# A change to a kernel

A Trainium2 kernel in Tile. Each change is traced through the code before it is run; then its result is given, and at the end why.

## The inputs

From the reference program:

~~~python
kernel_name = 'mk_macaron_d2_jaxref_r8_69f16f'
~~~

The reference program's inputs, by name, type and shape:

~~~text
L0_attn_x: float32 [16, 256, 128]
L0_attn_w_qkv: float32 [384, 128]
L0_attn_w_proj: float32 [128, 128]
L0_ffn_W_r: float32 [128, 128]
L0_ffn_W_k: float32 [128, 128]
L0_ffn_W_v: float32 [128, 128]
L0_ffn_mu_r: float32 [128]
L0_ffn_mu_k: float32 [128]
L1_attn_Wq: float32 [128, 128]
L1_attn_bq: float32 [128]
L1_attn_Wk: float32 [128, 128]
L1_attn_Wv: float32 [128, 128]
L1_attn_bv: float32 [128]
L1_attn_Wo: float32 [128, 128]
L1_attn_bo: float32 [128]
L1_attn_lna_w: float32 [128]
L1_attn_lnb_w: float32 [128]
L1_attn_lnc_w: float32 [8]
L1_attn_lnd_w: float32 [8]
L1_attn_lq_w: float32 [8, 8]
L1_attn_lq_b: float32 [8]
L1_attn_lk_w: float32 [8, 8]
L1_attn_lk_b: float32 [8]
L1_attn_lv_w: float32 [8, 8]
L1_attn_lv_b: float32 [8]
L1_attn_threshold: float32 []
L1_attn_temp_base: float32 []
L1_attn_factor: float32 []
L1_ffn_Wr: float32 [128, 8]
L1_ffn_br: float32 [8]
L1_ffn_W1: float32 [8, 128, 256]
L1_ffn_b1: float32 [8, 256]
L1_ffn_W2: float32 [8, 256, 128]
L1_ffn_b2: float32 [8, 128]
~~~

## The kernel

This version passes the check below. Parts that the changes do not touch are left out, as marked.

~~~python
from contextlib import ExitStack
import numpy as np
import concourse.bass as bass
import concourse.tile as tile
from concourse import mybir
from concourse._compat import with_exitstack
from concourse.masks import make_causal_mask, make_identity
F32 = mybir.dt.float32
BF16 = mybir.dt.bfloat16
AF = mybir.ActivationFunctionType
ALU = mybir.AluOpType
AX = mybir.AxisListType
PSUM = bass.MemoryType.PSUM
P = 128
B, T, C = 16, 256, 128
NT = B * T // P
TPB = T // P
NBLK = NT // 4
H, HD = 16, 8
NG, GH = 4, 4
VW = HD + 1
NE, FF = 8, 256
NFC = FF // P
LN_EPS = 1e-5
NEG = -1e30
MATS = ["rT", "kT", "vT", "a0vT", "projT", "qT1", "kT1", "vT1", "oT1", "lqT", "lkT", "lvT"]
ROWS = ["bq", "bo", "lnc", "lnd", "lqb", "lkb", "lvb"]
COLS = ["mu_r", "mu_k", "lna", "lnb", "bv"]
@with_exitstack
def macaron_kernel(
# ... lines 31 to 39 left out
    wr_in: bass.AP,
    w1_in: bass.AP,
    b1_in: bass.AP,
    w2_in: bass.AP,
    b2_in: bass.AP,
    out: bass.AP,
):
    nc = tc.nc
    V, S, G, PE = nc.vector, nc.scalar, nc.gpsimd, nc.tensor
    keep = ctx.enter_context(tc.tile_pool(name="keep", bufs=1))
    ps = ctx.enter_context(tc.tile_pool(name="ps", bufs=2, space=PSUM))
    def kept(name, shape, dt=F32):
        return keep.tile(shape, dt, tag=name, name=name)
    def bank(tag, name):
        return ps.tile([P, 512], F32, tag=tag, name=name)
    x = kept("x", [P, NT, C])
    x_src = x_in.rearrange("b (t p) c -> p (b t) c", p=P)
    out_dst = out.rearrange("b (t p) c -> p (b t) c", p=P)
    mats = kept("mats", [P, len(MATS), P])
    cols = kept("cols", [P, len(COLS)])
    nc.scalar.dma_start(cols, cols_in)
    for n in range(NBLK):
        nc.sync.dma_start(x[:, 4 * n : 4 * n + 4, :], x_src[:, 4 * n : 4 * n + 4, :])
    nc.scalar.dma_start(mats[:, 0:3, :], mats_in[:, 0:3, :])
    nc.scalar.dma_start(mats[:, 3:, :], mats_in[:, 3:, :])
    qkpad = kept("qkpad", [P, 2, NG, P])
    nc.scalar.dma_start(qkpad, qkpad_in)
    rows = kept("rows", [P, len(ROWS), P])
    nc.gpsimd.dma_start(rows.rearrange("p r c -> p (r c)"), rows_in.partition_broadcast(P))
    br = kept("br", [P, NE])
    nc.gpsimd.dma_start(br, br_in.partition_broadcast(P))
    scal = kept("scal", [P, 3])
    nc.gpsimd.dma_start(scal, scal_in.partition_broadcast(P))
    wr = kept("wr", [P, NE])
    nc.gpsimd.dma_start(wr, wr_in)
    b1 = kept("b1", [P, NE, NFC])
    nc.gpsimd.dma_start(b1, b1_in)
    b2 = kept("b2", [NE, C])
    nc.gpsimd.dma_start(b2, b2_in)
    w1 = kept("w1", [P, NE, FF])
    nc.sync.dma_start(w1, w1_in.rearrange("e h f -> h e f"))
    w2 = kept("w2", [P, NE, NFC, C])
    for e in range(NE):
        nc.sync.dma_start(w2[:, e], w2_in[e].rearrange("(c p) h -> p c h", p=P))
    mat = {n: mats[:, i, :] for i, n in enumerate(MATS)}
    row = {n: rows[:, i, :] for i, n in enumerate(ROWS)}
    col = {n: cols[:, i : i + 1] for i, n in enumerate(COLS)}
    ident = kept("ident", [P, P])
    make_identity(nc, ident)
    ident_b = kept("ident_b", [P, P], BF16)
    make_identity(nc, ident_b)
    causal_b = kept("causal_b", [P, P], BF16)
    make_causal_mask(nc, causal_b, mask_val=NEG)
    ones = kept("ones", [P, P])
    G.memset(ones, 1.0)
# ... lines 95 to 97 left out
    G.memset(m100, -100.0)
    pos = kept("pos", [P, TPB])
    G.iota(pos, pattern=[[P, TPB]], base=0, channel_multiplier=1, allow_small_or_imprecise_dtypes=True)
    first = kept("first", [P, NE])
    G.iota(first, pattern=[[-1, NE]], base=NE, channel_multiplier=0, allow_small_or_imprecise_dtypes=True)
    vpad = [kept(f"vpad{i}", [P, TPB, H, 32]) for i in range(2)]
    for a in vpad:
        G.memset(a, 0.0)
        G.memset(a[:, :, :, HD:VW], 1.0)
    big = [kept(f"big{i}", [P, NT, C]) for i in range(5)]
    def norm_stats(pool):
        mv = pool.tile([P, NT, 2], F32, tag="mv", name="mv", bufs=1)
        for t in range(NT):
            st = pool.tile([P, 6], F32, tag="st", name="st", bufs=4)
            V.bn_stats(st, x[:, t, :])
            V.bn_aggr(mv[:, t, :], st)
        rstd = pool.tile([P, NT], F32, tag="rstd", name="rstd", bufs=1)
        S.activation(rstd, mv[:, :, 1], AF.Sqrt, bias=eps[:, 0:1])
        V.reciprocal(rstd, rstd)
        return mv, rstd
    def norm_transposed(pool, stats, t0, n):
        mv, rstd = stats
        xh = pool.tile([P, n, C], F32, tag="xh", name="xh")
        pt = bank("m", "xh_t")
        for i in range(n):
            t = t0 + i
            V.tensor_scalar(
                xh[:, i, :], x[:, t, :], mv[:, t, 0:1], rstd[:, t : t + 1], ALU.subtract, ALU.mult
            )
            PE.transpose(pt[:, i * P : (i + 1) * P], xh[:, i, :], ident)
        return pt
    def ffn0(name):
        with tc.tile_pool(name=name, bufs=2) as wk:
            stats = norm_stats(wk)
            for n in range(NBLK):
                pt = norm_transposed(wk, stats, 4 * n, 4)
                xT = wk.tile([P, 2, T + 1], F32, tag="xT", name="xT")
                G.memset(xT[:, :, 0:1], 0.0)
                S.copy(xT[:, :, 1:], pt.rearrange("p (b t) -> p b t", b=2))
                d = wk.tile([P, 2, T], F32, tag="d", name="d")
                G.tensor_tensor(d, xT[:, :, 1:], xT[:, :, 0:T], ALU.subtract)
                xr = wk.tile([P, 2, T], F32, tag="xr", name="xr")
                xk = wk.tile([P, 2, T], F32, tag="xk", name="xk")
                V.scalar_tensor_tensor(xk, d, col["mu_k"], xT[:, :, 0:T], ALU.mult, ALU.add)
                V.scalar_tensor_tensor(xr, d, col["mu_r"], xT[:, :, 0:T], ALU.mult, ALU.add)
                xr = xr.rearrange("p b t -> p (b t)")
                xk = xk.rearrange("p b t -> p (b t)")
                pk = bank("s", "pk")
                PE.matmul(pk, mat["kT"], xk, start=True, stop=True)
                kr = wk.tile([P, 512], F32, tag="kr", name="kr")
                S.activation(kr, pk, AF.Relu)
                ka = wk.tile([P, 512], F32, tag="ka", name="ka")
                G.tensor_tensor(ka, kr, kr, ALU.mult)
                pr = bank("u", "pr")
                for i in range(4):
                    c = slice(i * P, (i + 1) * P)
                    PE.matmul(pr[:, c], xr[:, c], mat["rT"], start=True, stop=True)
                sg = wk.tile([P, 512], F32, tag="sg", name="sg")
                S.activation(sg, pr, AF.Sigmoid)
                pv = bank("pt", "pv")
                for i in range(4):
                    c = slice(i * P, (i + 1) * P)
                    PE.matmul(pv[:, c], ka[:, c], mat["vT"], start=True, stop=True)
                rv = wk.tile([P, 512], F32, tag="rv", name="rv")
                V.tensor_tensor(rv, pv, sg, ALU.mult)
                xb = x[:, 4 * n : 4 * n + 4, :].rearrange("p t c -> p (t c)")
                V.scalar_tensor_tensor(xb, rv, 0.5, xb, ALU.mult, ALU.add)
    def pipelined(items, stages, lags):
        for i in range(len(items) + lags[-1]):
            for stage, lag in zip(stages, lags):
                if 0 <= i - lag < len(items):
                    stage(items[i - lag])
    def head_out(u, h):
        g, r = (h // GH) % 2, 32 * (h % GH)
        return u[r : r + 32, g * T : (g + 1) * T]
    def turned_back(us):
        pm = bank("m", "u_t")
        for g in range(2):
            for t in range(TPB):
                o = (t * 2 + g) * P
                PE.transpose(pm[:, o : o + P], us[:, g * T + t * P : g * T + (t + 1) * P], ident)
        return pm.rearrange("p (t h w) -> p t h w", t=TPB, w=32)
    def attn0():
        with tc.tile_pool(name="attn0", bufs=2) as wk:
            stats = norm_stats(wk)
            seq, head = {}, {}
            def prepare(b):
                pt = norm_transposed(wk, stats, TPB * b, TPB)
                xT = wk.tile([P, T], F32, tag="xT", name="xT")
                S.copy(xT, pt[:, :T])
                qT = wk.tile([P, NG, T], F32, tag="qT", name="qT")
                kT = wk.tile([P, NG, T], F32, tag="kT", name="kT")
                for w, dst in ((0, qT), (1, kT)):
                    for g in range(0, NG, 2):
                        pq = bank("m", "pq")
                        for i in range(2):
                            PE.matmul(
                                pq[:, i * T : (i + 1) * T], qkpad[:, w, g + i, :], xT, start=True, stop=True
                            )
                        d = dst[:, g : g + 2, :].rearrange("p g t -> p (g t)")
                        if w == 0:
                            S.mul(d, pq, HD**-0.5)
                        else:
                            V.tensor_copy(d, pq)
                pv = bank("m", "pv0")
                for t in range(TPB):
                    c = slice(t * P, (t + 1) * P)
                    PE.matmul(pv[:, c], xT[:, c], mat["a0vT"], start=True, stop=True)
                va = vpad[b % 2]
                V.tensor_copy(
                    va[:, :, :, 0:HD], pv[:, :T].rearrange("p (t h d) -> p t h d", t=TPB, h=H)
                )
                W = H * VW
                v0, v1 = va[:, 0, :, 0:VW], va[:, 1, :, 0:VW]
                psum = bank("m", "psum_v")
                PE.matmul(psum[:, 0:W], ones, v1, start=True, stop=True)
                PE.matmul(psum[:, W : 2 * W], ones, v0, start=True, stop=False)
                PE.matmul(psum[:, W : 2 * W], ones, v1, start=False, stop=True)
                vs = wk.tile([P, 2, H, VW], F32, tag="vs", name="vs")
                S.copy(vs.rearrange("p k h d -> p (k h d)"), psum[:, : 2 * W])
                negm = wk.tile([P, H, TPB], F32, tag="negm", name="negm")
                seq[b] = {"qT": qT, "kT": kT, "va": va, "vs": vs, "negm": negm}
            def scores(item):
                b, h = item
                if b == 0 and h == 0:
                    prepare(0)
                if h == 8 and b + 1 < B:
                    prepare(b + 1)
                if h == 7 and b > 0:
                    finish(b - 1)
                qT, kT, negm = seq[b]["qT"], seq[b]["kT"], seq[b]["negm"]
                g, r = h // GH, 32 * (h % GH)
                rr = slice(r, r + HD)
                s = bank("s", "s0")
                PE.matmul(s[:, 0:P], qT[rr, g, 0:P], kT[rr, g, 0:P], start=True, stop=False)
                PE.matmul(s[:, 0:P], ident_b, causal_b, start=False, stop=True)
                PE.matmul(s[:, P : 3 * P], qT[rr, g, P:T], kT[rr, g, :], start=True, stop=False)
                PE.matmul(s[:, 2 * P : 3 * P], ident_b, causal_b, start=False, stop=True)
                e = wk.tile([P, 3 * P], F32, tag="e", name="e", bufs=3)
                V.tensor_scalar(e, s[:, : 3 * P], -100.0, 100.0, ALU.max, ALU.min)
                V.tensor_reduce(negm[:, h, 0:1], e[:, 0:P], AX.X, ALU.max, negate=True)
                V.tensor_reduce(negm[:, h, 1:2], e[:, P : 3 * P], AX.X, ALU.max, negate=True)
                S.activation(e[:, 0:P], e[:, 0:P], AF.Exp, bias=negm[:, h, 0:1])
                S.activation(e[:, P : 3 * P], e[:, P : 3 * P], AF.Exp, bias=negm[:, h, 1:2])
                head[item] = e
            def turn(item):
                e = head[item]
                pt = bank("pt", "pt0")
                for i in range(3):
                    c = slice(i * P, (i + 1) * P)
                    PE.transpose(pt[:, c], e[:, c], ident)
                eT = wk.tile([P, 3 * P], F32, tag="eT", name="eT", bufs=3)
                S.copy(eT, pt[:, : 3 * P])
                head[item] = eT
            def weigh(item):
                b, h = item
                eT = head.pop(item)
                va = seq[b]["va"]
                if h % 8 == 0:
                    seq[b]["u"] = bank("u", "u0")
                u = head_out(seq[b]["u"], h)
                PE.matmul(u, va[:, 0, h, :], eT[:, 0:T], start=True, stop=False)
                PE.matmul(u[:, P:T], va[:, 1, h, :], eT[:, T:], start=False, stop=True)
                if h % 8 == 7:
                    us = wk.tile([P, 512], F32, tag="us", name="us")
                    V.tensor_copy(us, seq[b]["u"])
                    seq[b]["us"] = us
            def gather(item):
                b, h = item
                if h % 8 < 7:
                    return
                q = seq[b]
                u = turned_back(q["us"])
                hs = slice(h - 7, h + 1)
                if h == 7:
                    q["uf"] = wk.tile([P, TPB, H, VW], F32, tag="uf", name="uf")
                    q["em"] = wk.tile([P, H], F32, tag="em", name="em")
                uf = q["uf"]
                S.activation(q["em"][:, hs], q["negm"][:, hs, 0], AF.Exp, bias=m100[:, 0:1])
                V.tensor_tensor(
                    uf[:, 0, hs], q["vs"][:, 0, hs], q["em"][:, hs].unsqueeze(2).to_broadcast([P, 8, VW]), ALU.mult
                )
                V.tensor_tensor(uf[:, 0, hs], u[:, 0, :, 0:VW], uf[:, 0, hs], ALU.add)
                V.tensor_copy(uf[:, 1, hs], u[:, 1, :, 0:VW])
                if h == H - 1:
                    combine(b)
            def combine(b):
                vs, uf = seq[b]["vs"], seq[b]["uf"]
                full = [P, H, VW]
                r = wk.tile([P, TPB, H], F32, tag="r", name="r")
                V.tensor_scalar(r, uf[:, :, :, HD], 1e-6, None, ALU.add)
                V.reciprocal(r, r)
                for t in range(TPB):
                    G.tensor_tensor(uf[:, t], uf[:, t], r[:, t].unsqueeze(2).to_broadcast(full), ALU.mult)
                    V.scalar_tensor_tensor(
                        uf[:, t].rearrange("p h d -> p (h d)"),
                        vs[:, 1].rearrange("p h d -> p (h d)"),
                        1e-8,
                        uf[:, t].rearrange("p h d -> p (h d)"),
                        ALU.mult,
                        ALU.add,
                    )
                V.reciprocal(r, uf[:, :, :, HD])
                o = wk.tile([P, TPB, H, HD], F32, tag="o", name="o")
                V.tensor_tensor(
                    o, uf[:, :, :, 0:HD], r.unsqueeze(3).to_broadcast([P, TPB, H, HD]), ALU.mult
                )
                seq[b] = o
            def finish(b):
                o = seq.pop(b).rearrange("p t h d -> p t (h d)")
                po = bank("m", "po")
                for t in range(TPB):
                    PE.transpose(po[:, t * P : (t + 1) * P], o[:, t, :], ident)
                oT = wk.tile([P, T], F32, tag="oT", name="oT")
                S.copy(oT, po[:, :T])
                pp = bank("m", "pp")
                for t in range(TPB):
                    c = slice(t * P, (t + 1) * P)
                    PE.matmul(pp[:, c], oT[:, c], mat["projT"], start=True, stop=True)
                xb = x[:, TPB * b : TPB * (b + 1), :].rearrange("p t c -> p (t c)")
                V.tensor_tensor(xb, pp[:, :T], xb, ALU.add)
            items = [(b, h) for b in range(B) for h in range(H)]
            pipelined(items, (scores, turn, weigh, gather), (0, 2, 3, 5))
            finish(B - 1)
    def moe(name, last):
        with tc.tile_pool(name=name, bufs=2) as wk:
            stats = norm_stats(wk)
            xT = big[0].rearrange("p t c -> p (t c)")
            lg = wk.tile([P, NT, NE], F32, tag="lg", name="lg", bufs=1)
            for n in range(NBLK):
                pt = norm_transposed(wk, stats, 4 * n, 4)
                S.copy(xT[:, n * 512 : (n + 1) * 512], pt)
                pl = bank("u", "pl")
# ... lines 331 to 342 left out
            def wide(a):
                return a.unsqueeze(2).to_broadcast(full)
            def temp(tag, shape):
                return wk.tile(shape, F32, tag=tag, name=tag, bufs=1)
            def top(tag, v):
                mx = temp(tag + "m", [P, NT])
                V.tensor_reduce(mx, v, AX.X, ALU.max)
                sel = temp(tag + "s", full)
                V.tensor_tensor(sel, v, wide(mx), ALU.is_equal)
                V.tensor_tensor(sel, sel, first.unsqueeze(1).to_broadcast(full), ALU.mult)
                at = temp(tag + "a", [P, NT])
                V.tensor_reduce(at, sel, AX.X, ALU.max)
                V.tensor_tensor(sel, sel, wide(at), ALU.is_equal)
                return mx, sel
# ... lines 357 to 372 left out
            for n in range(NBLK):
# ... lines 374 to 378 left out
                gT = wk.tile([NE, 512], F32, tag="gT", name="gT")
                S.copy(gT, pg[0:NE, :])
                pb = bank("m", "pb")
                for i in range(4):
                    c = slice(i * P, (i + 1) * P)
                    PE.matmul(pb[:, c], gT[:, c], b2, start=True, stop=True)
                xb = x[:, 4 * n : 4 * n + 4, :].rearrange("p t c -> p (t c)")
                V.tensor_tensor(xb, pb, xb, ALU.add)
                hidden = {}
                def up(e):
                    hT = wk.tile([P, NFC, 512], F32, tag="hT", name="hT", bufs=3)
                    for f, tag in ((0, "s"), (1, "u")):
                        ph = bank(tag, "ph")
                        PE.matmul(
                            ph, w1[:, e, f * P : (f + 1) * P], xT[:, n * 512 : (n + 1) * 512], start=True, stop=True
                        )
                        if f == 0:
                            S.activation(hT[:, f, :], ph, AF.Relu, bias=b1[:, e, f : f + 1])
                        else:
                            V.tensor_scalar(hT[:, f, :], ph, b1[:, e, f : f + 1], 0.0, ALU.add, ALU.max)
                    hidden[e] = hT
                def down(e):
# ... lines 401 to 416 left out
    def attn1():
# ... lines 418 to 422 left out
        with tc.tile_pool(name="attn1", bufs=2) as wk, tc.tile_pool(name="attn1k", bufs=1) as kp:
            def small(name, shape):
                return kp.tile(shape, F32, tag=name, name=name)
            def two(r):
                return r.unsqueeze(1).to_broadcast([P, TPB, P])
            def tiles(a, b):
                return a[:, TPB * b : TPB * (b + 1), :]
            def grouped(a):
                return a.rearrange("p t (h d) -> p (t h) d", d=HD)
# ... lines 432 to 438 left out
            def center_heads(pp, bias_row, dst, b, sums):
                raw = wk.tile([P, TPB, C], F32, tag="raw", name="raw")
                V.tensor_tensor(raw, pp[:, :T].rearrange("p (t c) -> p t c", t=TPB), two(bias_row), ALU.add)
                mean = wk.tile([P, TPB * H], F32, tag="mean", name="mean")
# ... lines 443 to 448 left out
                sq = wk.tile([P, TPB, C], F32, tag="sq", name="sq")
# ... lines 450 to 453 left out
            def to_rstd(a):
                S.activation(a, a, AF.Sqrt, bias=eps[:, 0:1], scale=1.0 / HD)
                V.reciprocal(a, a)
            def project_q(b):
                pt = bank("m", "qc_t")
                for t in range(TPB):
                    PE.transpose(pt[:, t * P : (t + 1) * P], qcur[:, TPB * b + t, :], ident)
                qcT = wk.tile([P, T], F32, tag="qcT", name="qcT")
                S.copy(qcT, pt[:, :T])
                pp = bank("m", "pqp")
                for t in range(TPB):
                    c = slice(t * P, (t + 1) * P)
                    PE.matmul(pp[:, c], qcT[:, c], mat["lqT"], start=True, stop=True)
                center_heads(pp, row["lqb"], cq, b, ssq)
# ... lines 468 to 482 left out
            with tc.tile_pool(name="attn1p", bufs=2) as prep:
                stats = norm_stats(prep)
                for b in range(B):
                    pt = norm_transposed(prep, stats, TPB * b, TPB)
                    xa = prep.tile([P, T], F32, tag="xa", name="xa")
                    xbt = prep.tile([P, T], F32, tag="xbt", name="xbt")
# ... lines 489 to 491 left out
                    for t in range(TPB):
                        c = slice(t * P, (t + 1) * P)
                        PE.matmul(pq[:, c], xa[:, c], mat["qT1"], start=True, stop=True)
                    for t in range(TPB):
                        V.scalar_tensor_tensor(
                            qcur[:, TPB * b + t, :], pq[:, t * P : (t + 1) * P], sc, bqs, ALU.mult, ALU.add
                        )
                    pk = bank("u", "pk1")
                    PE.matmul(pk[:, 0:T], mat["kT1"], xbt, start=True, stop=True)
                    PE.matmul(pk[:, T : 2 * T], mat["vT1"], xbt, start=True, stop=True)
                    kT = prep.tile([P, T], F32, tag="kT1", name="kT1")
                    S.mul(kT, pk[:, 0:T], sc)
                    vT = prep.tile([P, T], F32, tag="vT1", name="vT1")
                    S.activation(vT, pk[:, T : 2 * T], AF.Identity, bias=col["bv"])
                    pp = bank("pt", "pp1")
                    for t in range(TPB):
                        c = slice(t * P, (t + 1) * P)
# ... lines 509 to 528 left out
            dsum = small("dsum", [P, 2, B])
            state = {"in_win": None, "mask": None, "done": None, "not_done": None}
            def iteration(it):
                with tc.tile_pool(name=f"attn1_{it}", bufs=2) as ip:
                    rounds(it, ip)
            def rounds(it, ip):
                to_rstd(ssq)
                seq, head = {}, {}
                in_win, mask = state["in_win"], state["mask"]
                def prepare(b):
                    va = vpad[b % 2]
                    tq = ip.tile([P, TPB, C], F32, tag="tq", name="tq")
                    V.tensor_tensor(
                        grouped(tq),
                        grouped(tiles(cq, b)),
                        ssq[:, TPB * H * b : TPB * H * (b + 1)].unsqueeze(2).to_broadcast(grp),
                        ALU.mult,
                    )
                    G.tensor_tensor(
                        qpad[:, :, :, 0:HD],
                        tq.rearrange("p t (h d) -> p t h d", h=H),
                        two(wq[:, it, :]).rearrange("p t (h d) -> p t h d", h=H),
                        ALU.mult,
                    )
                    G.tensor_copy(
                        kpad[:, :, :, 0:HD], tiles(sk, b).rearrange("p t (h d) -> p t h d", h=H)
                    )
                    G.tensor_copy(
                        va[:, :, :, 0:HD], tiles(vp, b).rearrange("p t (h d) -> p t h d", h=H)
                    )
                    if mask is not None:
                        G.tensor_copy(
                            kpad[:, :, :, HD : HD + 1].rearrange("p t h o -> p t (h o)"),
                            mask.unsqueeze(2).to_broadcast([P, TPB, H]),
                        )
                    qT = ip.tile([P, NG, T], F32, tag="qT", name="qT")
                    kT = ip.tile([P, NG, T], F32, tag="kT", name="kT")
                    for src, dst, copy in ((qpad, qT, S.copy), (kpad, kT, V.tensor_copy)):
                        src = src.rearrange("p t h w -> p t (h w)")
                        for g in range(0, NG, 2):
                            pm = bank("m", "pad_t")
                            for i in range(2):
                                for t in range(TPB):
                                    o = i * T + t * P
                                    PE.transpose(
                                        pm[:, o : o + P], src[:, t, (g + i) * P : (g + i + 1) * P], ident
                                    )
                            copy(dst[:, g : g + 2, :].rearrange("p g t -> p (g t)"), pm)
                    seq[b] = {"qT": qT, "kT": kT, "va": va}
                def scores(item):
                    b, h = item
                    if b == 0 and h == 0:
                        prepare(0)
                    if h == 9 and b + 1 < B:
                        prepare(b + 1)
                    if h == 7 and b > 0:
                        finish(b - 1)
                    qT, kT = seq[b]["qT"], seq[b]["kT"]
                    g, r = h // GH, 32 * (h % GH)
                    rr = slice(r, r + HD + 1)
                    s = bank("s", "s1")
                    for t in range(TPB):
                        PE.matmul(
                            s[:, t * T : (t + 1) * T], qT[rr, g, t * P : (t + 1) * P], kT[rr, g, :], start=True, stop=True
                        )
                    negm = ip.tile([P, TPB], F32, tag="negm", name="negm", bufs=4)
                    V.tensor_reduce(
                        negm, s.rearrange("p (t k) -> p t k", t=TPB), AX.X, ALU.max, negate=True
                    )
                    e = ip.tile([P, TPB, T], F32, tag="e", name="e", bufs=3)
                    for t in range(TPB):
                        S.activation(
                            e[:, t, :], s[:, t * T : (t + 1) * T], AF.Exp, bias=negm[:, t : t + 1]
                        )
                    head[item] = e
                def turn(item):
                    e = head[item]
                    pt = bank("pt", "pt1")
                    eT = ip.tile([P, TPB, TPB, P], F32, tag="eT", name="eT")
                    for k in range(TPB):
                        for t in range(TPB):
                            o = (k * TPB + t) * P
                            PE.transpose(pt[:, o : o + P], e[:, t, k * P : (k + 1) * P], ident)
                    dst = eT.rearrange("p k t q -> p (k t q)")
                    if item[1] % 2:
                        V.tensor_copy(dst, pt)
                    else:
                        S.copy(dst, pt)
                    head[item] = eT
                def weigh(item):
                    b, h = item
                    eT = head.pop(item)
                    if h % 8 == 0:
                        seq[b]["u"] = bank("u", "u1")
                    u = head_out(seq[b]["u"], h)
                    for k in range(TPB):
                        PE.matmul(
                            u, seq[b]["va"][:, k, h, :], eT[:, k].rearrange("p t q -> p (t q)"), start=(k == 0), stop=(k == TPB - 1)
                        )
                    if h % 8 == 7:
                        us = ip.tile([P, 512], F32, tag="us", name="us")
                        V.tensor_copy(us, seq[b]["u"])
                        seq[b]["us"] = us
                def gather(item):
                    b, h = item
                    if h % 8 < 7:
                        return
                    u = turned_back(seq[b]["us"])
                    if h == 7:
                        if it == 0:
                            o = tiles(out0, b)
                        elif it == 1:
                            o = tiles(out1, b)
                        else:
                            o = ip.tile([P, TPB, C], F32, tag="o2", name="o2")
                        seq[b]["o"] = o
                    o = seq[b]["o"]
                    rec = ip.tile([P, TPB, 8], F32, tag="rec", name="rec")
                    V.reciprocal(rec, u[:, :, :, HD])
                    if in_win is not None:
                        V.tensor_tensor(rec, rec, in_win.unsqueeze(2).to_broadcast([P, TPB, 8]), ALU.mult)
                    V.tensor_tensor(
                        o.rearrange("p t (h d) -> p t h d", h=H)[:, :, h - 7 : h + 1],
                        u[:, :, :, 0:HD],
                        rec.unsqueeze(3).to_broadcast([P, TPB, 8, HD]),
                        ALU.mult,
                    )
                    if h == H - 1:
                        update(b, o)
                def update(b, o):
                    seq[b] = o
                    if it < 2:
                        d = o
                        if it == 1:
                            d = wk.tile([P, TPB, C], F32, tag="sq", name="diff")
                            G.tensor_tensor(d, o, tiles(out0, b), ALU.subtract)
                        V.tensor_reduce(
                            dsum[:, it, b : b + 1],
                            d.rearrange("p t c -> p (t c)"),
                            AX.X,
                            ALU.add,
                            apply_absolute_value=True,
                        )
                        G.tensor_tensor(tiles(qcur, b), tiles(qcur, b), o, ALU.add)
                    else:
                        V.tensor_scalar(o, o, state["not_done"], None, ALU.mult)
                        V.scalar_tensor_tensor(o, tiles(out1, b), state["done"], o, ALU.mult, ALU.add)
                def finish(b):
                    o = seq.pop(b)
                    if it < 2:
                        project_q(b)
                        return
                    po = bank("m", "po1")
                    for t in range(TPB):
                        PE.transpose(po[:, t * P : (t + 1) * P], o[:, t, :], ident)
                    oT = wk.tile([P, T], F32, tag="qcT", name="oT")
                    S.copy(oT, po[:, :T])
                    pp = bank("m", "pp2")
                    for t in range(TPB):
                        c = slice(t * P, (t + 1) * P)
                        PE.matmul(pp[:, c], oT[:, c], mat["oT1"], start=True, stop=True)
                    y = wk.tile([P, TPB, C], F32, tag="raw", name="y")
                    V.tensor_tensor(y, pp[:, :T].rearrange("p (t c) -> p t c", t=TPB), two(row["bo"]), ALU.add)
                    G.tensor_tensor(tiles(x, b), tiles(x, b), y, ALU.add)
                items = [(b, h) for b in range(B) for h in range(H)]
                pipelined(items, (scores, turn, weigh, gather), (0, 2, 3, 5))
                finish(B - 1)
            def mean_diff(it):
                tot = small(f"tot{it}", [P, 1])
                V.tensor_reduce(tot, dsum[:, it, :], AX.X, ALU.add)
                pd = bank("m", "pd")
                PE.matmul(pd[:, 0:1], ones, tot, start=True, stop=True)
                diff = small(f"diff{it}", [P, 1])
                V.tensor_scalar(diff, pd[:, 0:1], 1.0 / (B * T * C), None, ALU.mult)
                return diff
            def steps(w):
                def clip(v):
                    return max(lo, min(T, v))
                up = clip(int(np.float32(w) * np.float32(1.1)))
                down = clip(int(np.float32(w) * np.float32(0.9))) if w > lo else clip(w)
                return up, down, clip(w)
            def flags(it, diff):
                big_d, small_d = small(f"big_d{it}", [P, 1]), small(f"small_d{it}", [P, 1])
                V.tensor_scalar(big_d, diff, 0.05, None, ALU.is_gt)
                V.tensor_scalar(small_d, diff, 0.001, None, ALU.is_lt)
                return big_d, small_d
            def set_window(it, cw):
                in_win, mask = small(f"in_win{it}", [P, TPB]), small(f"mask{it}", [P, TPB])
                V.tensor_scalar(in_win, pos, cw, None, ALU.is_lt)
                V.tensor_scalar(mask, in_win, -1.0, -NEG, ALU.add, ALU.mult)
                state["in_win"], state["mask"] = in_win, mask
# ... lines 720 to 736 left out
            for w in sorted({up, down, same}):
                u2, d2, s2 = steps(w)
                V.tensor_scalar(is_w, cw1, float(w), None, ALU.is_equal)
                V.tensor_scalar(part, large1, float(u2 - s2), float(s2), ALU.mult, ALU.add)
                V.scalar_tensor_tensor(part, small1, float(d2 - s2), part, ALU.mult, ALU.add)
                V.scalar_tensor_tensor(cw2, part, is_w, cw2, ALU.mult, ALU.add)
            set_window(2, cw2)
            iteration(2)
    ffn0("ffn0a")
    attn0()
    ffn0("ffn0b")
    moe("moe_a", last=False)
    attn1()
    moe("moe_b", last=True)
def _laid_out(i):
    f32 = np.float32
    g = {k: np.asarray(v) for k, v in i.items()}
    def per_head(w):
        m = np.zeros((C, C), f32)
        for h in range(H):
            m[h * HD : (h + 1) * HD, h * HD : (h + 1) * HD] = w.T
        return m
# ... lines 759 to 765 left out
    qkpad = np.zeros((C, 2, NG, GH, 32), f32)
    for w in range(2):
        qkpad[:, w, :, :, :HD] = wqkv[w].T.reshape(C, NG, GH, HD)
    rows = {
        "bq": g["L1_attn_bq"], "bo": g["L1_attn_bo"],
        "lnc": np.tile(g["L1_attn_lnc_w"], H), "lnd": np.tile(g["L1_attn_lnd_w"], H),
        "lqb": np.tile(g["L1_attn_lq_b"], H), "lkb": np.tile(g["L1_attn_lk_b"], H), "lvb": np.tile(g["L1_attn_lv_b"], H),
# ... lines 773 to 791 left out
def kernel(**inputs):
# ... lines 793 to 796 left out
    for name, a in _laid_out(inputs).items():
        a = np.ascontiguousarray(a)
        arrays[f"in_{name}"] = a
        args.append(nc.dram_tensor(f"in_{name}", a.shape, mybir.dt.from_np(a.dtype), kind="ExternalInput").ap())
    args.append(nc.dram_tensor("out", (B, T, C), F32, kind="ExternalOutput").ap())
# ... lines 802 to 806 left out
~~~

## The check

Each version is built for the chip and then run in the instruction-level simulator with its race detector on. The run must end, and the outputs must be finite and agree with the reference within bounds. A version can fail by a data race, a semaphore race, a deadlock, NaN or inf, wrong values, a read of memory that it has not written, or a refusal by the build. The simulator fills memory that was never written with NaN and refuses most reads of bytes that still belong to an earlier tile. Tile gives a tile its slot at its first write; tiles of one tag take their slots in the order in which the code first writes them, while other ready work may be reordered; a deadlock over slots is found when the kernel is built.

## Change 1, to the kernel above

~~~diff
--- before.py
+++ after.py
@@ -47,11 +47,12 @@
     nc = tc.nc
     V, S, G, PE = nc.vector, nc.scalar, nc.gpsimd, nc.tensor
     keep = ctx.enter_context(tc.tile_pool(name="keep", bufs=1))
-    ps = ctx.enter_context(tc.tile_pool(name="ps", bufs=2, space=PSUM))
+    ps = ctx.enter_context(tc.tile_pool(name="ps", bufs=1, space=PSUM))
+    banks = {"s": 4, "pt": 2, "u": 1, "m": 1}
     def kept(name, shape, dt=F32):
         return keep.tile(shape, dt, tag=name, name=name)
     def bank(tag, name):
-        return ps.tile([P, 512], F32, tag=tag, name=name)
+        return ps.tile([P, 512], F32, tag=tag, name=name, bufs=banks[tag])
     x = kept("x", [P, NT, C])
     x_src = x_in.rearrange("b (t p) c -> p (b t) c", p=P)
     out_dst = out.rearrange("b (t p) c -> p (b t) c", p=P)
@@ -62,8 +63,6 @@
         nc.sync.dma_start(x[:, 4 * n : 4 * n + 4, :], x_src[:, 4 * n : 4 * n + 4, :])
     nc.scalar.dma_start(mats[:, 0:3, :], mats_in[:, 0:3, :])
     nc.scalar.dma_start(mats[:, 3:, :], mats_in[:, 3:, :])
-    qkpad = kept("qkpad", [P, 2, NG, P])
-    nc.scalar.dma_start(qkpad, qkpad_in)
     rows = kept("rows", [P, len(ROWS), P])
     nc.gpsimd.dma_start(rows.rearrange("p r c -> p (r c)"), rows_in.partition_broadcast(P))
     br = kept("br", [P, NE])
@@ -76,11 +75,6 @@
     nc.gpsimd.dma_start(b1, b1_in)
     b2 = kept("b2", [NE, C])
     nc.gpsimd.dma_start(b2, b2_in)
-    w1 = kept("w1", [P, NE, FF])
-    nc.sync.dma_start(w1, w1_in.rearrange("e h f -> h e f"))
-    w2 = kept("w2", [P, NE, NFC, C])
-    for e in range(NE):
-        nc.sync.dma_start(w2[:, e], w2_in[e].rearrange("(c p) h -> p c h", p=P))
     mat = {n: mats[:, i, :] for i, n in enumerate(MATS)}
     row = {n: rows[:, i, :] for i, n in enumerate(ROWS)}
     col = {n: cols[:, i : i + 1] for i, n in enumerate(COLS)}
@@ -105,6 +99,15 @@
         G.memset(a, 0.0)
         G.memset(a[:, :, :, HD:VW], 1.0)
     big = [kept(f"big{i}", [P, NT, C]) for i in range(5)]
+    qkpad = big[4][:, 0 : 2 * NG, :].rearrange("p (w g) c -> p w g c", w=2)
+    nc.scalar.dma_start(qkpad, qkpad_in)
+    w1 = big[1][:, 0 : NE * NFC, :].rearrange("p (e c) f -> p e (c f)", e=NE)
+    w2 = big[1][:, NE * NFC :, :].rearrange("p (e c) h -> p e c h", e=NE)
+    def load_experts():
+        for e in range(NE):
+            nc.sync.dma_start(w1[:, e], w1_in[e])
+            nc.sync.dma_start(w2[:, e], w2_in[e].rearrange("(c p) h -> p c h", p=P))
+    load_experts()
     def norm_stats(pool):
         mv = pool.tile([P, NT, 2], F32, tag="mv", name="mv", bufs=1)
         for t in range(NT):
@@ -148,7 +151,7 @@
                 S.activation(kr, pk, AF.Relu)
                 ka = wk.tile([P, 512], F32, tag="ka", name="ka")
                 G.tensor_tensor(ka, kr, kr, ALU.mult)
-                pr = bank("u", "pr")
+                pr = bank("s", "pr")
                 for i in range(4):
                     c = slice(i * P, (i + 1) * P)
                     PE.matmul(pr[:, c], xr[:, c], mat["rT"], start=True, stop=True)
@@ -167,6 +170,22 @@
             for stage, lag in zip(stages, lags):
                 if 0 <= i - lag < len(items):
                     stage(items[i - lag])
+    def attend(scores, soften, turn, weigh, gather):
+        items = [(b, g) for b in range(B) for g in range(NG)]
+        def at(i):
+            return items[i] if 0 <= i < len(items) else None
+        for i in range(len(items) + 3):
+            if at(i):
+                scores(at(i))
+            if at(i - 2):
+                weigh(at(i - 2))
+            for j in range(GH):
+                if at(i):
+                    soften(at(i), j)
+                if at(i - 1):
+                    turn(at(i - 1), j)
+            if at(i - 3):
+                gather(at(i - 3))
     def head_out(u, h):
         g, r = (h // GH) % 2, 32 * (h % GH)
         return u[r : r + 32, g * T : (g + 1) * T]
@@ -180,7 +199,7 @@
     def attn0():
         with tc.tile_pool(name="attn0", bufs=2) as wk:
             stats = norm_stats(wk)
-            seq, head = {}, {}
+            seq, rows_of, cols_of = {}, {}, {}
             def prepare(b):
                 pt = norm_transposed(wk, stats, TPB * b, TPB)
                 xT = wk.tile([P, T], F32, tag="xT", name="xT")
@@ -213,63 +232,72 @@
                 PE.matmul(psum[:, 0:W], ones, v1, start=True, stop=True)
                 PE.matmul(psum[:, W : 2 * W], ones, v0, start=True, stop=False)
                 PE.matmul(psum[:, W : 2 * W], ones, v1, start=False, stop=True)
-                vs = wk.tile([P, 2, H, VW], F32, tag="vs", name="vs")
+                vs = wk.tile([P, 2, H, VW], F32, tag="vs", name="vs", bufs=3)
                 S.copy(vs.rearrange("p k h d -> p (k h d)"), psum[:, : 2 * W])
-                negm = wk.tile([P, H, TPB], F32, tag="negm", name="negm")
+                negm = wk.tile([P, H, TPB], F32, tag="negm", name="negm", bufs=3)
                 seq[b] = {"qT": qT, "kT": kT, "va": va, "vs": vs, "negm": negm}
             def scores(item):
-                b, h = item
-                if b == 0 and h == 0:
+                b, g = item
+                if b == 0 and g == 0:
                     prepare(0)
-                if h == 8 and b + 1 < B:
+                if g == 2 and b + 1 < B:
                     prepare(b + 1)
-                if h == 7 and b > 0:
-                    finish(b - 1)
-                qT, kT, negm = seq[b]["qT"], seq[b]["kT"], seq[b]["negm"]
-                g, r = h // GH, 32 * (h % GH)
-                rr = slice(r, r + HD)
-                s = bank("s", "s0")
-                PE.matmul(s[:, 0:P], qT[rr, g, 0:P], kT[rr, g, 0:P], start=True, stop=False)
-                PE.matmul(s[:, 0:P], ident_b, causal_b, start=False, stop=True)
-                PE.matmul(s[:, P : 3 * P], qT[rr, g, P:T], kT[rr, g, :], start=True, stop=False)
-                PE.matmul(s[:, 2 * P : 3 * P], ident_b, causal_b, start=False, stop=True)
-                e = wk.tile([P, 3 * P], F32, tag="e", name="e", bufs=3)
+                qT, kT = seq[b]["qT"], seq[b]["kT"]
+                ss = [bank("s", "s0") for _ in range(GH)]
+                for o, n, q in ((0, P, 0), (P, T, P)):
+                    for j, s in enumerate(ss):
+                        r = slice(32 * j, 32 * j + HD)
+                        PE.matmul(s[:, o : o + n], qT[r, g, q : q + P], kT[r, g, 0:n], start=True, stop=False)
+                    for s in ss:
+                        PE.matmul(s[:, o + n - P : o + n], ident_b, causal_b, start=False, stop=True)
+                for j, s in enumerate(ss):
+                    rows_of[b, GH * g + j] = s
+            def soften(item, j):
+                b, h = item[0], GH * item[1] + j
+                s, negm = rows_of[b, h], seq[b]["negm"]
+                e = wk.tile([P, 3 * P], F32, tag="e", name="e", bufs=6)
                 V.tensor_scalar(e, s[:, : 3 * P], -100.0, 100.0, ALU.max, ALU.min)
                 V.tensor_reduce(negm[:, h, 0:1], e[:, 0:P], AX.X, ALU.max, negate=True)
                 V.tensor_reduce(negm[:, h, 1:2], e[:, P : 3 * P], AX.X, ALU.max, negate=True)
                 S.activation(e[:, 0:P], e[:, 0:P], AF.Exp, bias=negm[:, h, 0:1])
                 S.activation(e[:, P : 3 * P], e[:, P : 3 * P], AF.Exp, bias=negm[:, h, 1:2])
-                head[item] = e
-            def turn(item):
-                e = head[item]
+                rows_of[b, h] = e
+            def turn(item, j):
+                b, h = item[0], GH * item[1] + j
+                e = rows_of.pop((b, h))
                 pt = bank("pt", "pt0")
                 for i in range(3):
                     c = slice(i * P, (i + 1) * P)
                     PE.transpose(pt[:, c], e[:, c], ident)
-                eT = wk.tile([P, 3 * P], F32, tag="eT", name="eT", bufs=3)
+                eT = wk.tile([P, 3 * P], F32, tag="eT", name="eT", bufs=6)
                 S.copy(eT, pt[:, : 3 * P])
-                head[item] = eT
+                cols_of[b, h] = eT
             def weigh(item):
-                b, h = item
-                eT = head.pop(item)
+                b, g = item
                 va = seq[b]["va"]
-                if h % 8 == 0:
+                if g % 2 == 0:
                     seq[b]["u"] = bank("u", "u0")
-                u = head_out(seq[b]["u"], h)
-                PE.matmul(u, va[:, 0, h, :], eT[:, 0:T], start=True, stop=False)
-                PE.matmul(u[:, P:T], va[:, 1, h, :], eT[:, T:], start=False, stop=True)
-                if h % 8 == 7:
+                heads = range(GH * g, GH * (g + 1))
+                for h in heads:
+                    u = head_out(seq[b]["u"], h)
+                    PE.matmul(u, va[:, 0, h, :], cols_of[b, h][:, 0:T], start=True, stop=False)
+                for h in heads:
+                    u = head_out(seq[b]["u"], h)
+                    PE.matmul(u[:, P:T], va[:, 1, h, :], cols_of.pop((b, h))[:, T:], start=False, stop=True)
+                if g % 2 == 1:
                     us = wk.tile([P, 512], F32, tag="us", name="us")
                     V.tensor_copy(us, seq[b]["u"])
                     seq[b]["us"] = us
             def gather(item):
-                b, h = item
-                if h % 8 < 7:
+                b, g = item
+                if g == 0 and b > 0:
+                    finish(b - 1)
+                if g % 2 == 0:
                     return
                 q = seq[b]
                 u = turned_back(q["us"])
-                hs = slice(h - 7, h + 1)
-                if h == 7:
+                hs = slice(GH * (g - 1), GH * (g + 1))
+                if g == 1:
                     q["uf"] = wk.tile([P, TPB, H, VW], F32, tag="uf", name="uf")
                     q["em"] = wk.tile([P, H], F32, tag="em", name="em")
                 uf = q["uf"]
@@ -279,7 +307,7 @@
                 )
                 V.tensor_tensor(uf[:, 0, hs], u[:, 0, :, 0:VW], uf[:, 0, hs], ALU.add)
                 V.tensor_copy(uf[:, 1, hs], u[:, 1, :, 0:VW])
-                if h == H - 1:
+                if g == NG - 1:
                     combine(b)
             def combine(b):
                 vs, uf = seq[b]["vs"], seq[b]["uf"]
@@ -316,8 +344,7 @@
                     PE.matmul(pp[:, c], oT[:, c], mat["projT"], start=True, stop=True)
                 xb = x[:, TPB * b : TPB * (b + 1), :].rearrange("p t c -> p (t c)")
                 V.tensor_tensor(xb, pp[:, :T], xb, ALU.add)
-            items = [(b, h) for b in range(B) for h in range(H)]
-            pipelined(items, (scores, turn, weigh, gather), (0, 2, 3, 5))
+            attend(scores, soften, turn, weigh, gather)
             finish(B - 1)
     def moe(name, last):
         with tc.tile_pool(name=name, bufs=2) as wk:
@@ -387,8 +414,8 @@
                 hidden = {}
                 def up(e):
                     hT = wk.tile([P, NFC, 512], F32, tag="hT", name="hT", bufs=3)
-                    for f, tag in ((0, "s"), (1, "u")):
-                        ph = bank(tag, "ph")
+                    for f in range(NFC):
+                        ph = bank("s", "ph")
                         PE.matmul(
                             ph, w1[:, e, f * P : (f + 1) * P], xT[:, n * 512 : (n + 1) * 512], start=True, stop=True
                         )
@@ -496,7 +523,7 @@
                         V.scalar_tensor_tensor(
                             qcur[:, TPB * b + t, :], pq[:, t * P : (t + 1) * P], sc, bqs, ALU.mult, ALU.add
                         )
-                    pk = bank("u", "pk1")
+                    pk = bank("s", "pk1")
                     PE.matmul(pk[:, 0:T], mat["kT1"], xbt, start=True, stop=True)
                     PE.matmul(pk[:, T : 2 * T], mat["vT1"], xbt, start=True, stop=True)
                     kT = prep.tile([P, T], F32, tag="kT1", name="kT1")
@@ -533,7 +560,7 @@
                     rounds(it, ip)
             def rounds(it, ip):
                 to_rstd(ssq)
-                seq, head = {}, {}
+                seq, rows_of, cols_of = {}, {}, {}
                 in_win, mask = state["in_win"], state["mask"]
                 def prepare(b):
                     va = vpad[b % 2]
@@ -576,65 +603,72 @@
                             copy(dst[:, g : g + 2, :].rearrange("p g t -> p (g t)"), pm)
                     seq[b] = {"qT": qT, "kT": kT, "va": va}
                 def scores(item):
-                    b, h = item
-                    if b == 0 and h == 0:
+                    b, g = item
+                    if b == 0 and g == 0:
                         prepare(0)
-                    if h == 9 and b + 1 < B:
+                    if g == 2 and b + 1 < B:
                         prepare(b + 1)
-                    if h == 7 and b > 0:
-                        finish(b - 1)
                     qT, kT = seq[b]["qT"], seq[b]["kT"]
-                    g, r = h // GH, 32 * (h % GH)
-                    rr = slice(r, r + HD + 1)
-                    s = bank("s", "s1")
+                    ss = [bank("s", "s1") for _ in range(GH)]
                     for t in range(TPB):
-                        PE.matmul(
-                            s[:, t * T : (t + 1) * T], qT[rr, g, t * P : (t + 1) * P], kT[rr, g, :], start=True, stop=True
-                        )
-                    negm = ip.tile([P, TPB], F32, tag="negm", name="negm", bufs=4)
+                        for j, s in enumerate(ss):
+                            r = slice(32 * j, 32 * j + HD + 1)
+                            PE.matmul(
+                                s[:, t * T : (t + 1) * T], qT[r, g, t * P : (t + 1) * P], kT[r, g, :], start=True, stop=True
+                            )
+                    for j, s in enumerate(ss):
+                        rows_of[b, GH * g + j] = s
+                def soften(item, j):
+                    b, h = item[0], GH * item[1] + j
+                    s = rows_of[b, h]
+                    negm = ip.tile([P, TPB], F32, tag="negm", name="negm", bufs=8)
                     V.tensor_reduce(
                         negm, s.rearrange("p (t k) -> p t k", t=TPB), AX.X, ALU.max, negate=True
                     )
-                    e = ip.tile([P, TPB, T], F32, tag="e", name="e", bufs=3)
+                    e = ip.tile([P, TPB, T], F32, tag="e", name="e", bufs=5)
                     for t in range(TPB):
-                        S.activation(
-                            e[:, t, :], s[:, t * T : (t + 1) * T], AF.Exp, bias=negm[:, t : t + 1]
-                        )
-                    head[item] = e
-                def turn(item):
-                    e = head[item]
+                        S.activation(e[:, t, :], s[:, t * T : (t + 1) * T], AF.Exp, bias=negm[:, t : t + 1])
+                    rows_of[b, h] = e
+                def turn(item, j):
+                    b, h = item[0], GH * item[1] + j
+                    e = rows_of.pop((b, h))
                     pt = bank("pt", "pt1")
-                    eT = ip.tile([P, TPB, TPB, P], F32, tag="eT", name="eT")
+                    eT = ip.tile([P, TPB, T], F32, tag="eT", name="eT", bufs=5)
                     for k in range(TPB):
                         for t in range(TPB):
                             o = (k * TPB + t) * P
                             PE.transpose(pt[:, o : o + P], e[:, t, k * P : (k + 1) * P], ident)
-                    dst = eT.rearrange("p k t q -> p (k t q)")
-                    if item[1] % 2:
+                    dst = eT.rearrange("p k q -> p (k q)")
+                    if j == 3:
                         V.tensor_copy(dst, pt)
                     else:
                         S.copy(dst, pt)
-                    head[item] = eT
+                    cols_of[b, h] = eT
                 def weigh(item):
-                    b, h = item
-                    eT = head.pop(item)
-                    if h % 8 == 0:
+                    b, g = item
+                    va = seq[b]["va"]
+                    if g % 2 == 0:
                         seq[b]["u"] = bank("u", "u1")
-                    u = head_out(seq[b]["u"], h)
+                    heads = range(GH * g, GH * (g + 1))
                     for k in range(TPB):
-                        PE.matmul(
-                            u, seq[b]["va"][:, k, h, :], eT[:, k].rearrange("p t q -> p (t q)"), start=(k == 0), stop=(k == TPB - 1)
-                        )
-                    if h % 8 == 7:
-                        us = ip.tile([P, 512], F32, tag="us", name="us")
+                        for h in heads:
+                            PE.matmul(
+                                head_out(seq[b]["u"], h), va[:, k, h, :], cols_of[b, h][:, k, :], start=(k == 0), stop=(k == TPB - 1)
+                            )
+                    for h in heads:
+                        del cols_of[b, h]
+                    if g % 2 == 1:
+                        us = ip.tile([P, 512], F32, tag="us", name="us", bufs=1)
                         V.tensor_copy(us, seq[b]["u"])
                         seq[b]["us"] = us
                 def gather(item):
-                    b, h = item
-                    if h % 8 < 7:
+                    b, g = item
+                    if g == 0 and b > 0:
+                        finish(b - 1)
+                    if g % 2 == 0:
                         return
                     u = turned_back(seq[b]["us"])
-                    if h == 7:
+                    if g == 1:
                         if it == 0:
                             o = tiles(out0, b)
                         elif it == 1:
@@ -648,12 +682,12 @@
                     if in_win is not None:
                         V.tensor_tensor(rec, rec, in_win.unsqueeze(2).to_broadcast([P, TPB, 8]), ALU.mult)
                     V.tensor_tensor(
-                        o.rearrange("p t (h d) -> p t h d", h=H)[:, :, h - 7 : h + 1],
+                        o.rearrange("p t (h d) -> p t h d", h=H)[:, :, GH * (g - 1) : GH * (g + 1)],
                         u[:, :, :, 0:HD],
                         rec.unsqueeze(3).to_broadcast([P, TPB, 8, HD]),
                         ALU.mult,
                     )
-                    if h == H - 1:
+                    if g == NG - 1:
                         update(b, o)
                 def update(b, o):
                     seq[b] = o
@@ -690,8 +724,7 @@
                     y = wk.tile([P, TPB, C], F32, tag="raw", name="y")
                     V.tensor_tensor(y, pp[:, :T].rearrange("p (t c) -> p t c", t=TPB), two(row["bo"]), ALU.add)
                     G.tensor_tensor(tiles(x, b), tiles(x, b), y, ALU.add)
-                items = [(b, h) for b in range(B) for h in range(H)]
-                pipelined(items, (scores, turn, weigh, gather), (0, 2, 3, 5))
+                attend(scores, soften, turn, weigh, gather)
                 finish(B - 1)
             def mean_diff(it):
                 tot = small(f"tot{it}", [P, 1])
@@ -741,6 +774,7 @@
                 V.scalar_tensor_tensor(part, small1, float(d2 - s2), part, ALU.mult, ALU.add)
                 V.scalar_tensor_tensor(cw2, part, is_w, cw2, ALU.mult, ALU.add)
             set_window(2, cw2)
+            load_experts()
             iteration(2)
     ffn0("ffn0a")
     attn0()
~~~

### Trace

1. Hunks in order.
 - The PSUM pool gets `banks = {"s": 4, "pt": 2, "u": 1, "m": 1}` in place of two slots per tag.
 - `qkpad`, `w1` and `w2` lose their own tiles.
 - They return as views of `big[4]` and `big[1]`, with `load_experts()`.
 - `pr` moves from tag "u" to "s".
 - `attend` is new; it walks groups of four heads.
 - attn0's `scores`, `soften`, `turn`, `weigh` and `gather` are regrouped; `vs` and `negm` have 3 slots, `e` and `eT` 6.
 - moe's `ph` tiles are all "s"; `pk1` is "s".
 - attn1's stages are regrouped: `e` 5, `eT` 5, `negm` 8, `us` 1.
 - `load_experts()` is called again before `iteration(2)`.

2. PSUM space: 4+2+1+1 = 8 tiles of [P,512] fp32, each 2 KiB. That is the 8 banks the Trainium skill's PSUM page gives.

3. Views. `big[i]` is [128, 32, 128]. `qkpad` takes slices 0:8 as (w=2, g=4), giving [P,2,4,128], the old shape. `w1` takes slices 0:16 as (e=8, c=2) and joins c with f, giving [P,8,256]; the two 128-runs are adjacent, so the merge is legal. `w2` takes 16:32, giving [P,8,2,128]. The DMAs fill `w1[:, e]` from `w1_in[e]`, [128,256] on both sides. The two views are disjoint and together cover all of `big[1]`.

4. Who overwrites the views? The printed ffn0 and attn0 touch no `big`. `qkpad` is last read in attn0's `prepare`. moe's printed use is `big[0]` for `xT`. attn1 names `qcur`, `cq`, `sk`, `vp`, `out0` and `out1`, and their binding is in left-out lines. So moe_a reads the first load, and attn1 overwrites it.

5. Is `big[1]` dead when the second `load_experts()` is placed? In iteration 2, `prepare` reads `cq`, `sk`, `vp` and `ssq`; `update` reads `out1`. `qcur` is used only under `if it < 2` (`update`, and `project_q` from `finish`), and `out0` only at it 0 and it 1. So the call is right if `big[1]` is `qcur` or `out0`, and wrong if it is `cq`, `sk`, `vp` or `out1`. The deciding line is not printed and is not guessed at. The DMA is a tracked write to the tile, so it waits for earlier readers; moe_b's reads wait for it.

6. `attend`, by hand. `items` has 64 entries; `at` returns a non-empty tuple, always truthy, or None.
 - i=0: `scores(0)`, then four `soften`.
 - i=1: `scores(1)`, then `soften(1,j)` and `turn(0,j)` alternately.
 - i=2: `scores(2)`, `weigh(0)`, `soften(2,j)`, `turn(1,j)`.
 - i=3: also `gather(0)`.
 - i=66, the last: only `gather(63)`; `weigh(63)` was at i=65.
 `rows_of` holds `s`, then `e`, and is popped by `turn`; `cols_of` is filled one trip before `weigh` removes it. No key is missing.

7. Slots for "s". `scores(i)` first writes four banks. The earlier four are last read in `soften(i-1, 0..3)`, earlier in the code: the clamp in attn0, the two Exp in attn1. So a slot always waits on earlier work.

8. Slots for `e`. At `soften(i,0)` the four of i-1 are live plus one, making 5. `turn(i-1,0)` then frees one, so the peak stays 5. attn1's `bufs=5` just holds it, and attn0 has 6. `eT`: `weigh(i-2)` precedes `turn(i-1,·)` in the trip, so four are live at most, against 5 or 6. attn1's `us`: written by `weigh` at trip idx+2, read by `gather` at idx+3, next written at idx+4. One slot suffices.

9. Single-slot "u" and "m". `weigh` takes "u" at even g; its copy into `us` comes at the next odd g, before the next even one. For "m": `norm_transposed`'s bank is copied to `xT` before `pq`; each `pq` is evacuated inside its loop; `pv0` and `psum_v` are each read before the next; `po`, then `oT`, then `pp` likewise; `turned_back`'s bank is consumed in the same `gather`. In every printed place the last read precedes the next first write, so code order is always a legal allocation order and no cycle arises. Banks in left-out parts of moe, `down` and lines 489 to 528 are not visible.

10. Lifetimes across batches. `prepare(b+1)` runs at trip 4b+2 and overwrites `vpad[(b+1)%2]`, last read by `weigh(b-1,3)` at trip 4b+1. `vs` of b-1 is still read by `combine(b-1)` at the end of trip 4b+2, so three are live, matching `bufs=3`. `negm` of b+1 is first written at trip 4b+4, with room. `finish(b-1)` runs at 4b+3, after `combine` or `update` stored `o`; the final `finish(B-1)` follows the loop. In attn1 it rewrites `cq` and `ssq` for b-1, whose reads by `prepare(b-1)` were issued long before.

11. Scores arithmetic in attn0. Pass (0,128,0): `s[:,0:128]` with keys 0:128, then causal on 0:128. Pass (128,256,128): `s[:,128:384]` with queries 128:256 and keys 0:256, then causal on 256:384. The second start=True clears the bank's bits, but the first group is closed and only its data matters. Its own columns keep their bits until the causal add. The four heads use row groups 0, 32, 64 and 96, each in its own bank, so the skill's TensorE row-tile collision is not met by concurrent heads. K=8 and K=9 stay inside a quadrant.

12. `weigh` opens four heads in one bank before closing any. Does one start=True wipe another's bits? The PSUM page makes the zero region bank × quadrant. `head_out` gives r = 0, 32, 64, 96 within a group, and each output fills 32 partitions. The open groups lie in different quadrants. The odd g's starts clear bits in columns 0:256, whose sums are already closed. The adds land right in both attentions.

13. Other indices. attn1's transpose offset (k*2+t)*128 matches `eT[:, k, :]` as [k, 256]. `gather`'s `hs` is 0:8 at g=1 and 8:16 at g=3, as before. `up` keeps its `f == 0` branch.

14. SBUF: 4+8+8 = 20 KiB freed. attn0 gains 4.5 + 4.5 KiB, about 1.1 KiB for `vs` and a little for `negm`. attn1 gains 4 + 6 KiB less 2, plus small tiles. Growth stays below what was freed.

15. Weighing: no printed line leads to a fault. The riskiest new access is the second `load_experts()` into `big[1]` during iteration 2, closed only if that buffer is `qcur` or `out0`; the `if it < 2` guards make those two dead. Were it another array, the outcome would be wrong values. The next risk is an unseen pair of "m" or "u" banks held at once, which would be a deadlock. A pass is forecast.

Verdict before the run: it passes the check (chance of passing: 77 in 100).

### Result

The version passed the check.

## Why change 1 passed

A near version deadlocked:

~~~text
DeadlockException: Deadlock detected!
Tile xh_2332 (needed by I-2334, InstTensorScalarPtr from kernel.py::127) is waiting for a slot of tag 'xh' (without tag= or offset=, a tile's tag is its name) of pool 'attn0' (bufs=2); all of that tag's slots are held by xh_1560, xh_1946.
Tile u_t_1288 (needed by I-1289, InstMatmult from kernel.py::181) is waiting for a slot of tag 'm' of pool 'ps' (bufs=1); all of that tag's slots are held by psum_v_1204.
Tile vs_1208 (needed by I-1209, InstTensorCopy from kernel.py::220) is waiting for a slot of tag 'vs' (without tag= or offset=, a tile's tag is its name) of pool 'attn0' (bufs=2); all of that tag's slots are held by vs_701, vs_850.
[cut]
~~~

From that version to this one (the hunks that bear on the fault; 4 others are left out):

~~~diff
--- before.py
+++ after.py
@@ -171,4 +171,20 @@
                 if 0 <= i - lag < len(items):
                     stage(items[i - lag])
+    def attend(scores, soften, turn, weigh, gather):
+        items = [(b, g) for b in range(B) for g in range(NG)]
+        def at(i):
+            return items[i] if 0 <= i < len(items) else None
+        for i in range(len(items) + 3):
+            if at(i):
+                scores(at(i))
+            if at(i - 2):
+                weigh(at(i - 2))
+            for j in range(GH):
+                if at(i):
+                    soften(at(i), j)
+                if at(i - 1):
+                    turn(at(i - 1), j)
+            if at(i - 3):
+                gather(at(i - 3))
     def head_out(u, h):
         g, r = (h // GH) % 2, 32 * (h % GH)
@@ -217,7 +233,7 @@
                 PE.matmul(psum[:, W : 2 * W], ones, v0, start=True, stop=False)
                 PE.matmul(psum[:, W : 2 * W], ones, v1, start=False, stop=True)
-                vs = wk.tile([P, 2, H, VW], F32, tag="vs", name="vs")
+                vs = wk.tile([P, 2, H, VW], F32, tag="vs", name="vs", bufs=3)
                 S.copy(vs.rearrange("p k h d -> p (k h d)"), psum[:, : 2 * W])
-                negm = wk.tile([P, H, TPB], F32, tag="negm", name="negm")
+                negm = wk.tile([P, H, TPB], F32, tag="negm", name="negm", bufs=3)
                 seq[b] = {"qT": qT, "kT": kT, "va": va, "vs": vs, "negm": negm}
             def scores(item):
@@ -327,6 +345,5 @@
                 xb = x[:, TPB * b : TPB * (b + 1), :].rearrange("p t c -> p (t c)")
                 V.tensor_tensor(xb, pp[:, :T], xb, ALU.add)
-            items = [(b, g) for b in range(B) for g in range(NG)]
-            pipelined(items, (scores, weigh, turn, gather), (0, 2, 1, 3))
+            attend(scores, soften, turn, weigh, gather)
             finish(B - 1)
     def moe(name, last):
~~~

The tightest place is `vs` in attn0. `prepare(b + 1)` runs in `scores` when g == 2, at trip 4b+2. `gather(at(i - 3))` reaches (b-1, 3) at the end of that same trip, and there `combine(b - 1)` makes the last read of that batch's `vs`. When the new `vs` is first written, those of b-1 and b are still live, so three slots are needed. `bufs=3` supplies them.

The near version had two slots and the same gather lag, `(0, 2, 1, 3)`. Its message shows the cycle. `vs_1208` waits on `vs_701` and `vs_850`, likely batches 2, 0 and 1. `u_t_1288` waits for the only "m" slot, held by `psum_v_1204`. That bank is freed only by the `S.copy` into `vs_1208`. The `vs_701` slot is freed only after `combine(0)`, which needs `u_t_1288`. The `xh` wait likely follows from it. The rule is the check's statement that a slot is given at first write, plus code order.

The passing parent also had two `vs` slots. There `gather` of (b-1, 15) fell at trip 16b+4, before `prepare(b + 1)` at 16b+8, and "m" had two banks. Whether `bufs=3` alone would mend the near version is not run; `attend` changed too.

On a chip. No chip run of this version is shown, and a pass in the simulator leaves that open.

The trace in hindsight. The forecast was right. Step 10 decided it: trips 4b+2 for both `prepare(b+1)` and `combine(b-1)`, with three `vs` live, recount correctly. Step 9 cleared "m" by code order, which holds only because every other tag, `vs` included, has slots enough. Step 15 ranked the second `load_experts()` and unseen banks as the chief risks and passed over `vs`, the place where the near version broke. Steps 4, 5 and 9 rested partly on left-out lines. The pass settles, for the simulator and these inputs, that the reload into `big[1]` harms no checked value and that unseen uses of "m" and "u" close no cycle. It does not show which array `big[1]` holds.

To carry over. When a pipeline's lags change and a shared PSUM tag drops to one bank, count for each SBUF tile evacuated from that bank how many batches are live at its first write, and check whether freeing the oldest needs the same bank.
